# A change to a kernel

A Trainium2 kernel in Tile for eight cores. Each change is traced through the code before it is run; then its result is given, and at the end why.

## The inputs

From the reference program:

~~~python
kernel_name = 'mk_perceiver_d1_seqx_r2_b2b66c'
~~~

The reference program's inputs, by name, type and shape, before any split over the cores:

~~~text
x: bfloat16 [1, 256, 512]
ctx_1024: bfloat16 [1, 25088, 512]
L0_xattn_Wq: bfloat16 [512, 512]
L0_xattn_Wk: bfloat16 [512, 512]
L0_xattn_Wv: bfloat16 [512, 512]
L0_xattn_Wo: bfloat16 [512, 512]
L0_attn_Wqk: bfloat16 [512, 1024]
L0_attn_bqk: bfloat16 [1024]
L0_attn_Wv: bfloat16 [512, 512]
L0_attn_bv: bfloat16 [512]
L0_attn_Wn: bfloat16 [512, 16]
L0_attn_bn: bfloat16 [16]
L0_attn_Wo: bfloat16 [512, 512]
L0_attn_bo: bfloat16 [512]
L0_ffn_w1_w: bfloat16 [2048, 512]
L0_ffn_w1_s: bfloat16 [2048]
L0_ffn_w2_w: bfloat16 [2048, 512]
L0_ffn_w2_s: bfloat16 [2048]
L0_ffn_h1_w: bfloat16 [2048, 2048]
L0_ffn_h1_s: bfloat16 [2048]
L0_ffn_h2_w: bfloat16 [2048, 2048]
L0_ffn_h2_s: bfloat16 [2048]
L0_ffn_w3_w: bfloat16 [512, 2048]
L0_ffn_w3_s: bfloat16 [512]
~~~

## The kernel

This version passes the check below. Lines that stand in the diff are not repeated here, as marked.

~~~python
from contextlib import ExitStack
import numpy as np
import ml_dtypes
from concourse import mybir
import concourse.bass as bass
BF = mybir.dt.bfloat16
F32 = mybir.dt.float32
AF = mybir.ActivationFunctionType
ALU = mybir.AluOpType
ET = mybir.EngineType
ALL = [list(range(8))]
A2A = dict(rearrange="R p S f -> S p R f")
AG = dict(repeat="R p f -> S p R f")
AGC = dict(repeat="R p c t -> S p c R t")
C8 = ("core_a", "core_b", "hbm")
def input_shard_spec():
    return {
        "ctx_1024": (None, C8, None),
        "L0_attn_Wv": (None, C8),
        "L0_attn_bv": (C8,),
        "L0_attn_Wn": (None, C8),
        "L0_attn_bn": (C8,),
        "L0_ffn_w1_w": (C8, None),
        "L0_ffn_w1_s": (C8,),
        "L0_ffn_w2_w": (C8, None),
        "L0_ffn_w2_s": (C8,),
        "L0_ffn_h1_w": (C8, None),
        "L0_ffn_h1_s": (C8,),
        "L0_ffn_h2_w": (C8, None),
        "L0_ffn_h2_s": (C8,),
        "L0_ffn_w3_w": (C8, None),
# ... lines 32 to 38 stand in the diff
    for sg in range(2):
        b = 25 * sg
        for j in range(8):
            for gi in range(2):
                c = {0: 1, 1: 1, 7: 0.5}.get(j, 2)
                due = b - 1.2 if j == 0 else (b + 1.2 if j == 1 else b + 4 * (j - 1) - 0.6)
                if j == 7:
# ... lines 46 to 56 stand in the diff
    pro = [t[2] for t in pend if t[0] < -0.5]
    pend = [t for t in pend if t[0] >= -0.5]
    per = 10.0
    cyc = []
    credit = 8.0
    cur = None
    for n in range(NCYC):
        credit += per
        todo = []
        while True:
            if cur is None:
                for t in pend:
                    if t[1] <= n:
                        cur = [t, 0]
                        pend.remove(t)
                        break
                if cur is None:
                    break
            t, i = cur
            if credit < t[3][i] * 0.5 and t[0] >= n + 1:
                break
            credit -= t[3][i]
            todo.append((t[2], i))
            cur = [t, i + 1] if i + 1 < len(t[3]) else None
        credit = min(credit, 10.0)
        cyc.append(todo)
    tail = []
    if cur:
        tail += [(cur[0][2], i) for i in range(cur[1], len(cur[0][3]))]
    for t in pend:
        tail += [(t[2], i) for i in range(len(t[3]))]
    return pro, cyc, tail
def kernel(tc, ins, outs):
    nc = tc.nc
    with ExitStack() as st, tc.manual_schedule(engines={ET.PE, ET.DVE, ET.Activation, ET.Pool, ET.SP}):
        body(tc, nc, ins, outs, st)
def body(tc, nc, ins, outs, st):
    PS = bass.MemoryType.PSUM
    W = st.enter_context(tc.tile_pool(name="w", bufs=1))
    kvp = st.enter_context(tc.tile_pool(name="kvp", bufs=8))
    small = st.enter_context(tc.tile_pool(name="small", bufs=2))
    spool = st.enter_context(tc.tile_pool(name="sp", bufs=9))
    pm = st.enter_context(tc.tile_pool(name="pm", bufs=2, space=PS))
    st_ps = ExitStack()
    ps = st_ps.enter_context(tc.tile_pool(name="ps", bufs=3, space=PS))
    ident_np = np.eye(128, dtype=np.float32)
    ident_d = nc.inline_tensor(ident_np.astype(ml_dtypes.bfloat16))
    i128 = np.arange(128)
    mask_d = nc.inline_tensor((i128[:, None] <= i128[None, :]).astype(ml_dtypes.bfloat16))
    sel_np = np.zeros((8, 128, 4, 64), dtype=np.float32)
    for r in range(8):
        for f in range(64):
            d = 64 * r + f
            sel_np[r, d % 128, d // 128, f] = 1.0
# ... lines 111 to 117 stand in the diff
    nc.scalar.dma_start(out=ident[:], in_=ident_d[:, :])
    WkT = [W.tile([128, 4, 256], BF, name=f"WkT{h}") for h in range(2)]
    WqT = [W.tile([128, 4, 256], BF, name=f"WqT{h}") for h in range(2)]
    WvT = [W.tile([128, 4, 256], BF, name=f"WvT{h}") for h in range(2)]
    WoT = W.tile([128, 4, 512], BF, name="WoT")
    ctx = ins["ctx_1024"]
    chunk0 = [0, 256, 512, 1024, 1536, 2048, 2560, 3072]
    ntok = [256, 256, 512, 512, 512, 512, 512, 64]
    ctxT = [W.tile([128, 4, ntok[j]], BF, name=f"ctxT{j}") for j in range(8)]
    def loc(t):
        if t < 4:
            return t // 2, (t % 2) * 128
        return 1 + t // 4, (t % 4) * 128
    def tdma(out, in_):
        nc.sync.dma_start(out=out, in_=in_, transpose=True)
    def wload(wt, nm, h):
# ... lines 134 to 142 stand in the diff
    cload(3)
    wload(WkT, "Wk", 1)
    wload(WqT, "Wq", 1)
    wload(WvT, "Wv", 1)
    for j in range(4, 8):
        cload(j)
    tdma(WoT[:], ins["L0_xattn_Wo"][:, :])
    w1T = W.tile([128, 4, 256], BF, name="w1T")
    w2T = W.tile([128, 4, 256], BF, name="w2T")
    h1T = W.tile([128, 16, 256], BF, name="h1T")
    h2T = W.tile([128, 16, 256], BF, name="h2T")
    w3T = W.tile([128, 16, 64], BF, name="w3T")
    tdma(w1T[:], ins["L0_ffn_w1_w"][:, :])
    tdma(w2T[:], ins["L0_ffn_w2_w"][:, :])
    tdma(h1T[:], ins["L0_ffn_h1_w"][:, :])
    tdma(h2T[:], ins["L0_ffn_h2_w"][:, :])
    tdma(w3T[:], ins["L0_ffn_w3_w"][:, :])
    eps = 1e-5
    def layernorm(out, x, P):
        bs = small.tile([128, 6], F32, name="bs")
        ag = small.tile([128, 2], F32, name="ag")
        rs = small.tile([128, 1], F32, name="rs")
        nc.vector.bn_stats(bs[0:P, :], x)
        nc.vector.bn_aggr(ag[0:P, :], bs[0:P, :])
        nc.vector.tensor_scalar(out=ag[0:P, 1:2], in0=ag[0:P, 1:2], scalar1=eps, scalar2=None, op0=ALU.add)
        nc.gpsimd.tensor_tensor(out=rs[0:P, :], in0=ag[0:P, 1:2], in1=mhalf[0:P, :], op=ALU.pow)
        nc.vector.tensor_scalar(out=out, in0=x, scalar1=ag[0:P, 0:1], scalar2=rs[0:P, :], op0=ALU.subtract, op1=ALU.mult)
    wup = W.tile([128, 256], BF, name="wup")
    nc.vector.memset(wup[:], 0.0)
    wps = ps.tile([128, 2, 512], F32, name="wps", tag="s")
    for i in range(18):
        nc.tensor.matmul(wps[:, 0, 0:256], lhsT=wup[:, 0:128], rhs=wup[:], start=True, stop=True)
    hxT = W.tile([128, 4, 256], BF, name="hxT")
    bs = W.tile([128, 2, 6], F32, name="xbs")
    mv = W.tile([128, 2, 2], F32, name="xmv")
    rs = W.tile([128, 2], F32, name="xrs")
    for t in range(2):
        nc.vector.bn_stats(bs[:, t, :], xx[:, t, :])
# ... lines 181 to 194 stand in the diff
    VS = {}
    acc = [W.tile([128, 2, 256], F32, name=f"acc{sg}") for sg in range(2)]
    S = {}
    def do_q(gp):
        for g2 in range(2):
# ... lines 200 to 206 stand in the diff
        qp = live["t"]
        for q in range(4):
            f = (g % 2) * 128 + 32 * q
            nc.tensor.matmul(qp[32 * q:32 * q + 32, :], lhsT=WqT[g // 2][:, c, f:f + 32], rhs=hxT[:, c, :],
                             start=c == 0, stop=c == 3, tile_position=(0, 32 * q), skip_group_check=True)
        if c == 3:
            nc.vector.tensor_copy(qT[:, g, :], qp[:])
    live = {}
    def do_K(sg, gi, j, c):
        n = ntok[j]
        if c == 0:
            live["t"] = pm.tile([128, 512], F32, name="kp", tag="m")
        kp = live["t"]
        for q in range(4):
            nc.tensor.matmul(kp[32 * q:32 * q + 32, 0:n], lhsT=WkT[sg][:, c, gi * 128 + 32 * q:gi * 128 + 32 * q + 32],
                             rhs=ctxT[j][:, c, :], start=c == 0, stop=c == 3, tile_position=(0, 32 * q), skip_group_check=True)
# ... lines 223 to 229 stand in the diff
        if i == 0:
            live["t"] = pm.tile([128, 2, 256], F32, name="vp", tag="m")
        vp = live["t"]
        t2, c = i // 4, i % 4
        j, o = loc(2 * tp + t2)
        for q in range(lo // 32, hi // 32):
            nc.tensor.matmul(vp[32 * q:32 * q + 32, t2, :], lhsT=ctxT[j][:, c, o + 32 * q - lo:o + 32 * q - lo + 32],
                             rhs=WvT[sg][:, c, :], start=c == 0, stop=c == 3,
                             tile_position=(0, 32 * q), skip_group_check=True)
        if i == 4 * nt - 1:
            vt = kvp.tile([128, 2, 256], BF, name="vt", bufs=9)
            VS[sg, tp] = vt
            nc.vector.tensor_copy(vt[lo:hi, 0:nt, :], vp[lo:hi, 0:nt, :])
    def do_AV(sg, qd, k):
        ts = QUADS[sg][qd]
        nt = len(ts)
        if k == 0:
            live["t"] = pm.tile([128, 2, 256], F32, name="ap", tag="m")
        ap = live["t"]
        g2, t2 = k // nt, k % nt
        t = ts[t2]
        lo, hi = (0, 128) if t < 24 else (64 * sg, 64 * sg + 64)
        for i in range(4):
            f = g2 * 128 + 32 * i
            nc.tensor.matmul(ap[32 * i:32 * i + 32, g2, :], lhsT=VS[sg, t // 2][lo:hi, t % 2, f:f + 32],
                             rhs=S[sg, t][lo:hi, i, g2, :], start=t2 == 0, stop=t2 == nt - 1,
                             tile_position=(lo, 32 * i), skip_group_check=True)
# ... lines 257 to 264 stand in the diff
                                        in0=acc[sg][:].rearrange("p g (s t) -> p g s t", s=8),
                                        in1=ap[:].rearrange("p g (s t) -> p g s t", s=8), op=ALU.add)
# ... lines 267 to 272 stand in the diff
        s = spool.tile([128, 4, 2, 256], BF, name="S")
        if t < 24:
            parts = [(sg, 0, 128)]
        else:
            parts = [(0, 0, 64), (1, 64, 64)]
        for u, lo, P in parts:
            S[u, t] = s
        for g2 in range(2):
            for i in range(4):
                for u, lo, P in parts:
                    nc.tensor.matmul(pr[i // 2][lo:lo + P, i % 2, g2 * 256:g2 * 256 + 256],
                                     lhsT=KT[u, g2, j][32 * i:32 * i + 32, o:o + P],
                                     rhs=qT[32 * i:32 * i + 32, 2 * u + g2, :], start=True, stop=True,
                                     tile_position=(32 * i, lo), skip_group_check=True)
        for p in range(2):
# ... lines 288 to 294 stand in the diff
    def o_exchange(sg):
        if sg == 0:
            with tc.collective(replica_groups=ALL, shared_outs=[orecv[0][:]], sems=1) as cc:
                exchange(cc, 0, orecv[0][:].rearrange("p r g t -> p r (g t)"), osend[0][:].rearrange("p r g t -> p r (g t)"), A2A, orecv[0][:])
    def exchange(cc, k, out, inp, pat, whole):
# ... lines 300 to 305 stand in the diff
    nc.sync.dma_start(out=mask[:], in_=mask_d[:, :])
    Wqk = ins["L0_attn_Wqk"]
    aWqk = W.tile([128, 4, 128], BF, name="aWqk")
    bqk = W.tile([128, 1], BF, name="bqk")
    aWo = W.tile([64, 8, 512], BF, name="aWo")
    aWv = W.tile([128, 4, 64], BF, name="aWv")
    abv = W.tile([1, 64], BF, name="abv")
    aWn = W.tile([128, 4, 2], BF, name="aWn")
    abn = W.tile([1, 2], BF, name="abn")
    abo = W.tile([1, 512], BF, name="abo")
    scb = W.tile([128, 8], BF, name="scb")
    s3b = W.tile([128, 64], BF, name="s3b")
    xo = W.tile([32, 512], BF, name="xo")
    sel = W.tile([128, 4, 64], BF, name="sel")
    pid = nc.sync.partition_id()
    for i in range(2):
        nc.sync.dma_start(out=aWqk[:, :, 64 * i:64 * i + 64], in_=Wqk[:, bass.ds(pid * 64 + 512 * i, 64)].rearrange("(c p) f -> p c f", p=128))
        nc.sync.dma_start(out=bqk[64 * i:64 * i + 64, :], in_=ins["L0_attn_bqk"][bass.ds(pid * 64 + 512 * i, 64)].rearrange("(p o) -> p o", o=1))
    nc.sync.dma_start(out=aWv[:], in_=ins["L0_attn_Wv"][:, :].rearrange("(c p) f -> p c f", p=128))
    nc.sync.dma_start(out=abv[:], in_=ins["L0_attn_bv"][:].rearrange("(o f) -> o f", o=1))
    nc.sync.dma_start(out=aWn[:], in_=ins["L0_attn_Wn"][:, :].rearrange("(c p) f -> p c f", p=128))
    nc.sync.dma_start(out=abn[:], in_=ins["L0_attn_bn"][:].rearrange("(o f) -> o f", o=1))
    nc.sync.dma_start(out=aWo[:], in_=ins["L0_attn_Wo"][:, :].rearrange("(c p) f -> p c f", p=64))
    nc.sync.dma_start(out=abo[:], in_=ins["L0_attn_bo"][:].rearrange("(o f) -> o f", o=1))
    for i, k in enumerate(["w1_s", "w2_s", "h1_s", "h2_s"]):
        nc.sync.dma_start(out=scb[:, 2 * i:2 * i + 2], in_=ins["L0_ffn_" + k][:].rearrange("(m p) -> p m", p=128))
    nc.sync.dma_start(out=s3b[:], in_=ins["L0_ffn_w3_s"][:].partition_broadcast(128))
    nc.sync.dma_start(out=xo[:], in_=ins["x"][0, bass.ds(pid * 32, 32), :])
    nc.sync.dma_start(out=sel[:], in_=sel_d[bass.ds(pid * 128, 128), :, :])
    sc32 = W.tile([128, 8], F32, name="sc32")
    b32 = W.tile([128, 1], F32, name="b32")
    ones = W.tile([1, 256], BF, name="ones")
    onesF = W.tile([128, 128], BF, name="onesF")
    epsT = W.tile([128, 1], F32, name="epsT")
# ... lines 340 to 345 stand in the diff
        nc.vector.memset(ones[:], 1.0)
        nc.vector.memset(onesF[:], 1.0 / 512.0)
        nc.vector.memset(epsT[:], 1e-5)
        nc.vector.memset(zer[:], 0.0)
        for h in range(2):
            nc.vector.tensor_copy(Wnr[:, :, 32 * h:32 * h + 32], aWn[:, :, h:h + 1].to_broadcast([128, 4, 32]))
# ... lines 352 to 372 stand in the diff
    tc, nc, W, pm, ins, outs, st = (env[k] for k in ("tc", "nc", "W", "pm", "ins", "outs", "st"))
    pt = st.enter_context(tc.tile_pool(name="pt", bufs=5, space=bass.MemoryType.PSUM, reuse_waits="tile"))
    def bank(shape, nm):
# ... lines 376 to 381 stand in the diff
    eps = 1e-5
    TT, CP, STT = nc.vector.tensor_tensor, nc.vector.tensor_copy, nc.vector.scalar_tensor_tensor
    mm = nc.tensor.matmul
    aT = W.tile([128, 4, 8, 32], BF, name="aT")
# ... lines 386 to 450 stand in the diff
            mm(qps[0:64, :], lhsT=aWqk[:, c, 0:64], rhs=aT[:, c, :, :], start=c == 0, stop=c == 3, tile_position=(0, 0), skip_group_check=True)
            mm(kps[64:128, :], lhsT=aWqk[:, c, 64:128], rhs=aT[:, c, :, :], start=c == 0, stop=c == 3, tile_position=(0, 64), skip_group_check=True)
        akT = W.tile([64, 256], BF, name="akT")
# ... lines 454 to 464 stand in the diff
            for h in range(2):
                dst = (spd[h][:, 0, :], spo[h][:], spd[h][:, 1, :])[blk]
                kl = 128 if blk == 2 else 0
# ... lines 468 to 487 stand in the diff
            for h in range(2):
                mm(cp[32 * h:32 * h + 32, 0:128] if j == 0 else cp[32 * h:32 * h + 32, 128:256],
                   lhsT=av[:, sl, 32 * h:32 * h + 32], rhs=sb(h),
                   start=j < 2, stop=j != 1, skip_group_check=True, tile_position=(0, 32 * h))
# ... lines 492 to 554 stand in the diff
~~~

## The check

Each version is built for the chip and then run in the instruction-level simulator with its race detector on. The run must end, and the outputs must be finite and agree with the reference within bounds. A version can fail by a data race, a semaphore race, a deadlock, NaN or inf, wrong values, a read of memory that it has not written, or a refusal by the build. The simulator fills memory that was never written with NaN and refuses most reads of bytes that still belong to an earlier tile. Tile gives a tile its slot at its first write; tiles of one tag take their slots in the order in which the code first writes them, while other ready work may be reordered; a deadlock over slots is found when the kernel is built. The race detector takes semaphore waits and drains, with what follows from them, as order. Queue order serves between TensorE's matmuls and transposes, except in the row-tile case below; on another engine it does not order a compute instruction's write after an earlier compute instruction's read, whatever the distance. It also counts as data races, when nothing orders them, two engines on one PSUM bank and 32-partition quadrant, reads included; two matmuls from different row tiles of one tiling mode into one bank and quadrant; and two Pool instructions in which different Q7 cores both read or both write the same 16 partitions, the cores being counted from each operand's start partition. A wait on an engine's compute instruction covers its earlier compute instructions. Most reads of SBUF or PSUM bytes last written under another tensor's name are refused, padding included.

## Change 1, to the kernel above

~~~diff
--- before.py
+++ after.py
@@ -32,7 +32,7 @@
         "L0_ffn_w3_s": (C8,),
     }
 QUADS = [[(0, 1, 2, 3), (4, 5, 6, 7), (8, 9, 10, 11), (12, 13, 14, 15), (16, 17, 18, 19), (20, 21, 22, 23, 24)],
-         [(0, 1, 2, 3, 24), (4, 5, 6, 7), (8, 9, 10, 11), (12, 13, 14, 15), (16, 17, 18, 19), (20, 21, 22), (23,)]]
+         [(0, 1, 2, 3, 24), (4, 5, 6, 7), (8, 9, 10, 11), (12, 13, 14, 15), (16, 17, 18, 19), ]]
 NCYC = 49
 def plan():
     pend = []
@@ -46,11 +46,12 @@
                     due = 22.6
                 pend.append((due + 0.1 * gi, -99, ("K", sg, gi, j), [c] * 4))
         for tp in range(13):
-            pend.append((b + 4 * (tp // 2) + 4.4 if tp < 12 else 26.5, -99, ("V", sg, tp), [1] * (8 if tp < 12 else 4)))
+            pend.append((min(b + 4 * (tp // 2) + 4.4, 47.0) if tp < 12 else 26.5, -99, ("V", sg, tp), [1] * (8 if tp < 12 else 4)))
         for qd, ts in enumerate(QUADS[sg]):
             hi = max(t for t in ts if t < 24 or sg == 0) + 1
-            rel = b + hi + (0 if (sg, qd) == (1, 5) else 1)
-            pend.append((b + hi + 2.6, rel, ("AV", sg, qd), [1] * (2 * len(ts))))
+            pend.append((b + hi + 2.6, b + hi + 1, ("AV", sg, qd), [1] * (2 * len(ts))))
+    pend.append((48.5, 47, ("INJ",), [1] * 4))
+    pend.append((48.6, 48, ("AVF",), [1] * 6))
     for g in (2, 3):
         pend.append((20.0 + 0.1 * g, -99, ("Q", g), [1] * 4))
     pend.sort(key=lambda t: (t[0], t[2]))
@@ -111,7 +112,7 @@
     sel_d = nc.inline_tensor(sel_np.reshape(1024, 4, 64).astype(ml_dtypes.bfloat16))
     mhalf = W.tile([128, 1], F32, name="mhalf")
     nc.gpsimd.memset(mhalf[:], -0.5)
-    xx = W.tile([128, 2, 512], BF, name="xx")
+    xx = W.tile([128, 2, 512], BF, name="xx", tag="xx")
     for t in range(2):
         nc.sync.dma_start(out=xx[:, t, :], in_=ins["x"][0, t * 128:(t + 1) * 128, :])
     ident = W.tile([128, 128], BF, name="ident")
@@ -134,9 +135,9 @@
         tdma(wt[h][:], ins["L0_xattn_" + nm][256 * h:256 * h + 256, :])
     def cload(j):
         tdma(ctxT[j][:], ctx[0, chunk0[j]:chunk0[j] + ntok[j], :])
-    wload(WqT, "Wq", 0)
     wload(WkT, "Wk", 0)
     cload(0)
+    wload(WqT, "Wq", 0)
     cload(1)
     wload(WvT, "Wv", 0)
     cload(2)
@@ -181,14 +182,16 @@
         nc.vector.bn_aggr(mv[:, t, :], bs[:, t, :])
     nc.vector.tensor_scalar(out=rs[:], in0=mv[:, :, 1], scalar1=eps, scalar2=None, op0=ALU.add)
     nc.gpsimd.tensor_tensor(out=rs[:], in0=rs[:], in1=mhalf[:].to_broadcast([128, 2]), op=ALU.pow)
-    hx = W.tile([128, 2, 512], BF, name="hx")
+    hx = W.tile([128, 2, 512], BF, name="hx", tag="hx")
     for t in range(2):
         nc.vector.tensor_scalar(out=hx[:, t, :], in0=xx[:, t, :], scalar1=mv[:, t, 0:1], scalar2=rs[:, t:t + 1], op0=ALU.subtract, op1=ALU.mult)
-    def hx_T():
-        for t in range(2):
-            tp = pm.tile([128, 4, 128], BF, name="tp", tag="m")
-            for c in range(4):
-                nc.tensor.transpose(tp[:, c, :], hx[:, t, c * 128:(c + 1) * 128], ident[:])
+    def hx_T(t):
+        tp = pm.tile([128, 4, 128], BF, name="tp", tag="m")
+        for c in range(4):
+            nc.tensor.transpose(tp[:, c, :], hx[:, t, c * 128:(c + 1) * 128], ident[:])
+        if t:
+            nc.scalar.activation(hxT[:, :, t * 128:(t + 1) * 128], tp[:], AF.Identity)
+        else:
             nc.vector.tensor_copy(hxT[:, :, t * 128:(t + 1) * 128], tp[:])
     qT = W.tile([128, 4, 256], BF, name="qT")
     KT = {}
@@ -200,7 +203,10 @@
             qp = pm.tile([128, 256], F32, name="qp", tag="m")
             for c in range(4):
                 nc.tensor.matmul(qp[:], lhsT=WqT[gp][:, c, g2 * 128:(g2 + 1) * 128], rhs=hxT[:, c, :], start=c == 0, stop=c == 3)
-            nc.vector.tensor_copy(qT[:, 2 * gp + g2, :], qp[:])
+            if g2:
+                nc.scalar.activation(qT[:, 2 * gp + g2, :], qp[:], AF.Identity)
+            else:
+                nc.vector.tensor_copy(qT[:, 2 * gp + g2, :], qp[:])
     def do_Q(g, c):
         if c == 0:
             live["t"] = pm.tile([128, 256], F32, name="qp", tag="m")
@@ -223,7 +229,10 @@
         if c == 3:
             kt = kvp.tile([128, 512], BF, name="kt", bufs=8)
             KT[sg, gi, j] = kt
-            nc.vector.tensor_copy(kt[:, 0:n], kp[:, 0:n])
+            if sg == 0 and j == 0:
+                nc.scalar.activation(kt[:, 0:n], kp[:, 0:n], AF.Identity)
+            else:
+                nc.vector.tensor_copy(kt[:, 0:n], kp[:, 0:n])
     def do_V(sg, tp, i):
         nt = 2 if tp < 12 else 1
         lo, hi = (0, 128) if tp < 12 else (64 * sg, 64 * sg + 64)
@@ -257,8 +266,8 @@
         if k == 2 * nt - 1:
             if qd == 0:
                 nc.vector.tensor_copy(acc[sg][:], ap[:])
-            elif qd == len(QUADS[sg]) - 1:
-                if sg == 0:
+            elif sg == 0 and qd == len(QUADS[sg]) - 1:
+                if True:
                     for wt in (WoT, w1T, w2T, h1T, h2T, w3T):
                         nc.vector.tensor_copy(osend[0][:, 0, 0, 0:1], wt[:, 0, 0:1])
                 nc.vector.tensor_tensor(out=osend[sg][:].rearrange("p s g t -> p g s t"),
@@ -267,6 +276,33 @@
                 o_exchange(sg)
             else:
                 nc.vector.tensor_tensor(out=acc[sg][:], in0=acc[sg][:], in1=ap[:], op=ALU.add)
+    fin = []
+    aa = W.tile([128, 2, 2, 256], BF, name="aa", tag="xx")
+    ahi, alo = aa[:, 0], aa[:, 1]
+    def do_INJ(k):
+        if k == 0:
+            nc.vector.tensor_copy(ahi, acc[1][:])
+            nc.vector.tensor_tensor(out=alo, in0=acc[1][:], in1=ahi, op=ALU.subtract)
+            fin.extend(pm.tile([128, 256], F32, name="fin", tag="m") for _ in range(2))
+        for i in range(4):
+            nc.tensor.matmul(fin[k % 2][32 * i:32 * i + 32, :], lhsT=ident[:, 32 * i:32 * i + 32],
+                             rhs=(ahi, alo)[k // 2][:, k % 2, :], start=k < 2, stop=False,
+                             tile_position=(0, 32 * i), skip_group_check=True)
+    def do_AVF(k):
+        t, g2 = 20 + k // 2, k % 2
+        for i in range(4):
+            f = g2 * 128 + 32 * i
+            nc.tensor.matmul(fin[g2][32 * i:32 * i + 32, :], lhsT=VS[1, t // 2][:, t % 2, f:f + 32],
+                             rhs=S[1, t][:, i, g2, :], start=False, stop=t == 23,
+                             tile_position=(0, 32 * i), skip_group_check=True)
+    def o_final():
+        for g2 in range(2):
+            o = osend[1][:, :, g2, :]
+            i = fin[g2][:].rearrange("p (s t) -> p s t", s=8)
+            if g2:
+                nc.scalar.activation(o, i, AF.Identity)
+            else:
+                nc.vector.tensor_copy(o, i)
     def do_scores(sg, t):
         j, o = loc(t)
         pr = [ps.tile([128, 2, 512], F32, name="sc", tag="s") for _ in range(2)]
@@ -288,7 +324,7 @@
             nc.scalar.activation(s[:, 2 * p:2 * p + 2, :, :], pr[p][:].rearrange("p i (g q) -> p i g q", g=2),
                                  AF.Sigmoid, scale=float(32 ** -0.5))
     def run(task, i):
-        {"K": do_K, "V": do_V, "AV": do_AV, "Q": do_Q}[task[0]](*task[1:], i)
+        {"K": do_K, "V": do_V, "AV": do_AV, "Q": do_Q, "INJ": do_INJ, "AVF": do_AVF}[task[0]](*task[1:], i)
     osend = [W.tile([128, 8, 2, 32], BF, name=f"osend{sg}") for sg in range(2)]
     orecv = [W.tile([128, 8, 2, 32], BF, name=f"orecv{sg}") for sg in range(2)]
     oT = [W.tile([128, 2, 32], BF, name=f"oT{sg}") for sg in range(2)]
@@ -300,6 +336,11 @@
         inc = cc.remote_dma_broadcast_einops(out, inp, remote_sem=cc.sems[k], **pat)
         cc.wait_inc(cc.sems[k], inc, acquire=[whole])
     def o_reduce(sg):
+        if sg == 1:
+            with nc.allow_low_precision("bf16 sum result"):
+                for g2 in range(2):
+                    nc.vector.tensor_reduce(out=oT[sg][:, g2, :], in_=orecv[sg][:, :, g2, :].rearrange("p r t -> p t r"), axis=mybir.AxisListType.X, op=ALU.add)
+            return
         with nc.allow_low_precision("bf16 sum result"):
             nc.vector.tensor_reduce(out=oT[sg][:], in_=orecv[sg][:].rearrange("p r g t -> p g t r"), axis=mybir.AxisListType.X, op=ALU.add)
     mask = W.tile([128, 128], BF, name="mask")
@@ -340,6 +381,33 @@
     zer = W.tile([128, 128], BF, name="zer")
     Wnr = W.tile([128, 4, 64], BF, name="Wnr")
     bnr = W.tile([1, 64], BF, name="bnr")
+    WoC = W.tile([128, 4, 512], BF, name="WoC")
+    aWoC = W.tile([64, 8, 512], BF, name="aWoC")
+    aboC = W.tile([1, 512], BF, name="aboC")
+    xoh = W.tile([32, 512], BF, name="xoh")
+    xol = W.tile([32, 512], BF, name="xol")
+    xof = W.tile([32, 512], F32, name="xof", tag="hx")
+    wm = W.tile([128, 16], F32, name="wm")
+    def centre(step):
+        if step < 4:
+            nc.vector.tensor_reduce(out=wm[:, step:step + 1], in_=WoT[:, step, :], axis=mybir.AxisListType.X, op=ALU.add)
+            nc.vector.tensor_scalar(out=wm[:, step:step + 1], in0=wm[:, step:step + 1], scalar1=1.0 / 512.0, scalar2=None, op0=ALU.mult)
+            nc.gpsimd.tensor_scalar(out=WoC[:, step, :], in0=WoT[:, step, :], scalar1=wm[:, step:step + 1], scalar2=None, op0=ALU.subtract)
+        elif step < 12:
+            k = step - 4
+            nc.vector.tensor_reduce(out=wm[0:64, step:step + 1], in_=aWo[:, k, :], axis=mybir.AxisListType.X, op=ALU.add)
+            nc.vector.tensor_scalar(out=wm[0:64, step:step + 1], in0=wm[0:64, step:step + 1], scalar1=1.0 / 512.0, scalar2=None, op0=ALU.mult)
+            nc.gpsimd.tensor_scalar(out=aWoC[:, k, :], in0=aWo[:, k, :], scalar1=wm[0:64, step:step + 1], scalar2=None, op0=ALU.subtract)
+        elif step == 12:
+            nc.vector.tensor_reduce(out=wm[0:1, 12:13], in_=abo[:], axis=mybir.AxisListType.X, op=ALU.add)
+            nc.vector.tensor_scalar(out=wm[0:1, 12:13], in0=wm[0:1, 12:13], scalar1=1.0 / 512.0, scalar2=None, op0=ALU.mult)
+            nc.gpsimd.tensor_scalar(out=aboC[:], in0=abo[:], scalar1=wm[0:1, 12:13], scalar2=None, op0=ALU.subtract)
+        else:
+            nc.vector.tensor_reduce(out=wm[0:32, 13:14], in_=xo[:], axis=mybir.AxisListType.X, op=ALU.add)
+            nc.vector.tensor_scalar(out=wm[0:32, 13:14], in0=wm[0:32, 13:14], scalar1=1.0 / 512.0, scalar2=None, op0=ALU.mult)
+            nc.gpsimd.tensor_scalar(out=xof[:], in0=xo[:], scalar1=wm[0:32, 13:14], scalar2=None, op0=ALU.subtract)
+            nc.gpsimd.tensor_copy(xoh[:], xof[:])
+            nc.gpsimd.tensor_tensor(out=xol[:], in0=xof[:], in1=xoh[:], op=ALU.subtract)
     def tail_consts():
         nc.vector.tensor_copy(sc32[:], scb[:])
         nc.vector.tensor_copy(b32[:], bqk[:])
@@ -352,21 +420,29 @@
             nc.vector.tensor_copy(bnr[:, 32 * h:32 * h + 32], abn[:, h:h + 1].to_broadcast([1, 32]))
         nc.vector.tensor_tensor(out=w3T[:], in0=w3T[:], in1=s3b[:].rearrange("p (o f) -> p o f", o=1).to_broadcast([128, 16, 64]), op=ALU.mult)
     pro, cyc, tail = plan()
-    hx_T()
-    for t in pro:
-        for i in range(4):
-            run(t, i)
+    assert pro == [("K", 0, 0, 0), ("K", 0, 1, 0)], pro
+    for i in range(4):
+        run(pro[0], i)
+    hx_T(0)
+    hx_T(1)
+    for i in range(4):
+        run(pro[1], i)
     do_q(0)
     for n in range(NCYC):
         do_scores(n // 25, n % 25)
         for t, i in cyc[n]:
             run(t, i)
-        if n == 30:
+        if n == 29:
             tail_consts()
+        if 30 <= n < 44:
+            centre(n - 30)
         if n == 38:
             o_reduce(0)
     for t, i in tail:
         run(t, i)
+    do_AVF(6)
+    do_AVF(7)
+    o_final()
     st_ps.close()
     tail_body(locals())
 def tail_body(env):
@@ -376,6 +452,7 @@
         return pt.tile(shape, F32, name=nm, tag="t")
     osend, orecv, oT, o_reduce, exchange = (env[k] for k in ("osend", "orecv", "oT", "o_reduce", "exchange"))
     WoT, w1T, w2T, h1T, h2T, w3T = (env[k] for k in ("WoT", "w1T", "w2T", "h1T", "h2T", "w3T"))
+    WoC, aWoC, aboC, xoh, xol = (env[k] for k in ("WoC", "aWoC", "aboC", "xoh", "xol"))
     aWqk, aWv, abv, abo, aWo, Wnr, bnr, ones, onesF, zer, sc32, b32, xo, sel, mask, ident, epsT, wup = (
         env[k] for k in ("aWqk", "aWv", "abv", "abo", "aWo", "Wnr", "bnr", "ones", "onesF", "zer", "sc32", "b32", "xo",
                          "sel", "mask", "ident", "epsT", "wup"))
@@ -386,65 +463,75 @@
     fT = W.tile([128, 4, 8, 32], BF, name="fT")
     rT = W.tile([128, 4, 8, 32], BF, name="rT")
     crecv = W.tile([64, 8, 32], BF, name="crecv")
-    hall = [[W.tile([128, 8, 2, 128], BF, name=f"hall{l}{h}") for h in range(2)] for l in range(3)]
+    hall = [[[W.tile([128, 8, 128], BF, name=f"hall{l}{h}{m}") for m in range(2)] for h in range(2)] for l in range(3)]
     yall = [W.tile([128, 8, 64], BF, name=f"yall{h}") for h in range(2)]
     dps = pt.tile([128, 512], F32, name="dps", tag="d", bufs=1)
     def warm(k):
         for _ in range(k):
             mm(dps[:, 0:128], lhsT=wup[:, 0:128], rhs=wup[:, 0:128], start=True, stop=True)
-    shared = [orecv[1], aT, crecv, fT, rT] + [t for l in hall for t in l] + yall
+    shared = [orecv[1], aT, crecv, fT, rT] + [t for l in hall for h in l for t in h] + yall
     with tc.collective(replica_groups=ALL, shared_outs=[t[:] for t in shared], sems=len(shared)) as cc:
         sem = {id(t): k for k, t in enumerate(shared)}
         def xch(whole, out, inp, pat):
             exchange(cc, sem[id(whole)], out, inp, pat, whole[:])
         xch(orecv[1], orecv[1][:].rearrange("p r g t -> p r (g t)"), osend[1][:].rearrange("p r g t -> p r (g t)"), A2A)
-        x1p = pm.tile([128, 4, 32], F32, name="x1p", tag="m")
-        mm(x1p[:].rearrange("p d t -> p (d t)"), lhsT=zer[:], rhs=zer[:], start=True, stop=False, skip_group_check=True)
+        def zeroed(nm):
+            p = bank([128, 4, 32], nm)
+            mm(p[:].rearrange("p d t -> p (d t)"), lhsT=zer[:], rhs=zer[:], start=True, stop=False, skip_group_check=True)
+            return p
+        def add(p, d, w, r, last=False):
+            mm(p[:, d, :], lhsT=w[..., d * 128:(d + 1) * 128], rhs=r, start=False, stop=last, skip_group_check=True)
+        x1p = zeroed("x1p")
         for d in range(4):
-            mm(x1p[:, d, :], lhsT=xo[:, d * 128:(d + 1) * 128], rhs=ident[0:32, 0:32], start=False, stop=False, skip_group_check=True)
+            add(x1p, d, xoh, ident[0:32, 0:32])
+            add(x1p, d, xol, ident[0:32, 0:32])
             for k in range(2):
-                mm(x1p[:, d, :], lhsT=WoT[:, k, d * 128:(d + 1) * 128], rhs=oT[0][:, k, :], start=False, stop=False, skip_group_check=True)
+                add(x1p, d, WoC[:, k, :], oT[0][:, k, :])
         warm(20)
         o_reduce(1)
-        for d in range(4):
-            for k in range(2):
-                mm(x1p[:, d, :], lhsT=WoT[:, 2 + k, d * 128:(d + 1) * 128], rhs=oT[1][:, k, :], start=False, stop=k == 1, skip_group_check=True)
+        for k in range(2):
+            for d in range(4):
+                add(x1p, d, WoC[:, 2 + k, :], oT[1][:, k, :], k == 1)
         junk = W.tile([128, 1], F32, name="junk")
         def prefetch(func):
             nc.scalar.activation(junk[:], epsT[:], func)
         def ln_T(src, nm, extra=None):
-            x = W.tile([128, 4, 32], F32, name="x" + nm)
-            xb = W.tile([128, 4, 32], BF, name="xb" + nm)
-            if extra is None:
-                CP(xb[:], src)
-                CP(x[:], src)
-            else:
-                TT(out=xb[:], in0=src, in1=extra, op=ALU.add)
-                TT(out=x[:], in0=src, in1=extra, op=ALU.add)
-            xc = W.tile([128, 4, 32], F32, name="xc" + nm)
             sq = W.tile([128, 4, 32], BF, name="sq" + nm)
             hs = W.tile([128, 4, 32], BF, name="hs" + nm)
             sd = W.tile([128, 32], F32, name="sd" + nm)
-            mp = bank([128, 32], "mp")
-            warm(3)
-            for c in range(4):
-                mm(mp[:], lhsT=onesF[:], rhs=xb[:, c, :], start=c == 0, stop=c == 3)
-            warm(6)
-            b = lambda ap: ap.rearrange("p (o t) -> p o t", o=1).to_broadcast([128, 4, 32])
-            TT(out=xc[:], in0=x[:], in1=b(mp[:]), op=ALU.subtract)
-            TT(out=sq[:], in0=xc[:], in1=xc[:], op=ALU.mult)
+            if extra is None:
+                xc = src
+                nc.scalar.activation(sq[:], xc, AF.Square)
+            else:
+                x = W.tile([128, 4, 32], F32, name="xres" + nm)
+                xc = x[:]
+                TT(out=xc, in0=src, in1=extra, op=ALU.add)
+                TT(out=sq[:], in0=xc, in1=xc, op=ALU.mult)
             vp = bank([128, 32], "vp")
+            warm(4)
             for c in range(4):
                 mm(vp[:], lhsT=onesF[:], rhs=sq[:, c, :], start=c == 0, stop=c == 3)
             nc.scalar.activation(sd[:], vp[:], AF.Sqrt, bias=epsT[:])
             nc.vector.reciprocal(sd[:], sd[:])
-            TT(out=hs[:], in0=xc[:], in1=b(sd[:]), op=ALU.mult)
-            return x, xb, hs
+            b = lambda ap: ap.rearrange("p (o t) -> p o t", o=1).to_broadcast([128, 4, 32])
+            TT(out=hs[:], in0=xc, in1=b(sd[:]), op=ALU.mult)
+            return hs
         prefetch(AF.Sqrt)
-        x1, x1b, hs1 = ln_T(x1p[:], "a")
+        hs1 = ln_T(x1p[:], "a")
+        x1c = W.tile([128, 4, 32], F32, name="x1c")
+        CP(x1c[:], x1p[:])
         prefetch(AF.Exp)
         xch(aT, aT[:], hs1[:], AGC)
-        warm(26)
+        xfp = bank([128, 4, 32], "xfp")
+        mm(xfp[:].rearrange("p d t -> p (d t)"), lhsT=zer[:], rhs=zer[:], start=True, stop=False, skip_group_check=True)
+        for d in range(4):
+            add(xfp, d, xo, ident[0:32, 0:32])
+            add(xfp, d, abo, ones[:, 0:32])
+            for k in range(4):
+                add(xfp, d, WoT[:, k, :], oT[k // 2][:, k % 2, :], k == 3)
+        xf = W.tile([128, 4, 32], F32, name="xf")
+        CP(xf[:], xfp[:])
+        warm(16)
         qps = bank([128, 256], "qps")
         kps = bank([128, 256], "kps")
         for c in range(4):
@@ -454,11 +541,10 @@
         aqT = W.tile([64, 256], BF, name="aqT")
         nc.vector.tensor_scalar(out=aqT[:], in0=qps[0:64, :], scalar1=b32[0:64, :], scalar2=None, op0=ALU.add)
         nc.scalar.activation(akT[:], kps[64:128, :], AF.Identity, bias=b32[64:128, :])
-        vps = pm.tile([128, 2, 64], F32, name="vps", tag="m")
-        for s in range(2):
-            for c in range(4):
-                mm(vps[:, s, :], lhsT=aT[:, c, 4 * s:4 * s + 4, :].rearrange("p r t -> p (r t)"), rhs=aWv[:, c, :], start=c == 0, stop=False)
-            mm(vps[:, s, :], lhsT=ones[:, 0:128], rhs=abv[:], start=False, stop=True)
+        np_ = pm.tile([64, 256], F32, name="np_", tag="m")
+        for c in range(4):
+            mm(np_[:], lhsT=Wnr[:, c, :], rhs=aT[:, c, :, :], start=c == 0, stop=False)
+        mm(np_[:], lhsT=bnr[:], rhs=ones[:], start=False, stop=True)
         spd = [bank([128, 2, 128], f"spd{h}") for h in range(2)]
         spo = [bank([128, 128], f"spo{h}") for h in range(2)]
         for blk in range(3):
@@ -468,20 +554,21 @@
                 ql = 0 if blk == 0 else 128
                 mm(dst, lhsT=akT[32 * h:32 * h + 32, kl:kl + 128], rhs=aqT[32 * h:32 * h + 32, ql:ql + 128],
                    start=True, stop=True, skip_group_check=True, tile_position=(32 * h, 0))
-        np_ = pm.tile([64, 256], F32, name="np_", tag="m")
-        for c in range(4):
-            mm(np_[:], lhsT=Wnr[:, c, :], rhs=aT[:, c, :, :], start=c == 0, stop=False)
-        mm(np_[:], lhsT=bnr[:], rhs=ones[:], start=False, stop=True)
+        vps = pm.tile([128, 2, 64], F32, name="vps", tag="m")
+        for s in range(2):
+            for c in range(4):
+                mm(vps[:, s, :], lhsT=aT[:, c, 4 * s:4 * s + 4, :].rearrange("p r t -> p (r t)"), rhs=aWv[:, c, :], start=c == 0, stop=False)
+            mm(vps[:, s, :], lhsT=ones[:, 0:128], rhs=abv[:], start=False, stop=True)
         av = W.tile([128, 2, 64], BF, name="av")
         en = W.tile([64, 256], F32, name="en")
         asd = [W.tile([128, 2, 128], BF, name=f"asd{h}") for h in range(2)]
         aso = [W.tile([128, 128], BF, name=f"aso{h}") for h in range(2)]
-        CP(av[:], vps[:])
         mk = mask[:].rearrange("p (o t) -> p o t", o=1).to_broadcast([128, 2, 128])
+        nc.scalar.activation(en[:], np_[:], AF.Exp, scale=-1.0)
         for h in range(2):
             TT(out=asd[h][:], in0=spd[h][:], in1=mk, op=ALU.mult)
             nc.scalar.activation(aso[h][:], spo[h][:], AF.Identity)
-        nc.scalar.activation(en[:], np_[:], AF.Exp, scale=-1.0)
+        nc.scalar.activation(av[:], vps[:], AF.Identity)
         prefetch(AF.Sqrt)
         cp = pm.tile([64, 256], F32, name="cp", tag="m")
         for j, (sl, sb) in enumerate(((0, lambda h: asd[h][:, 0, :]), (0, lambda h: aso[h][:]), (1, lambda h: asd[h][:, 1, :]))):
@@ -492,63 +579,66 @@
         csend = W.tile([64, 8, 32], BF, name="csend")
         TT(out=csend[:].rearrange("p s t -> p (s t)"), in0=cp[:], in1=en[:], op=ALU.mult)
         xch(crecv, crecv[:], csend[:], A2A)
-        x2p = pm.tile([128, 4, 32], F32, name="x2p", tag="m")
-        mm(x2p[:].rearrange("p d t -> p (d t)"), lhsT=zer[:], rhs=zer[:], start=True, stop=False, skip_group_check=True)
+        x2p = zeroed("x2p")
         for d in range(4):
-            mm(x2p[:, d, :], lhsT=abo[:, d * 128:(d + 1) * 128], rhs=ones[:, 0:32], start=False, stop=False, skip_group_check=True)
+            add(x2p, d, aboC, ones[:, 0:32])
         warm(16)
-        for d in range(4):
-            for k in range(8):
-                mm(x2p[:, d, :], lhsT=aWo[:, k, d * 128:(d + 1) * 128], rhs=crecv[:, k, :], start=False, stop=k == 7, skip_group_check=True)
-        x2, x2b, hs2 = ln_T(x2p[:], "f", extra=x1[:])
+        for k in range(8):
+            for d in range(4):
+                add(x2p, d, aWoC[:, k, :], crecv[:, k, :], k == 7)
+        hs2 = ln_T(x2p[:], "f", extra=x1c[:])
         prefetch(AF.Silu)
         xch(fT, fT[:], hs2[:], AGC)
+        xgp = zeroed("xgp")
+        for k in range(8):
+            for d in range(4):
+                add(xgp, d, aWo[:, k, :], crecv[:, k, :], k == 7)
+        x2b = W.tile([128, 4, 32], BF, name="x2b")
+        TT(out=x2b[:], in0=xgp[:], in1=xf[:], op=ALU.add)
         xch(rT, rT[:], x2b[:], AGC)
-        warm(24)
+        warm(10)
         hid = {}
+        def send(l, h, m, ho):
+            xch(hall[l][h][m], hall[l][h][m][:], ho[:], AG)
         def glu(h):
-            pa = [bank([128, 2, 128], f"pg{i}") for i in range(2)]
-            for i, w in enumerate((w1T, w2T)):
-                for m in range(2):
+            for m in range(2):
+                pa = [bank([128, 128], f"pg{i}") for i in range(2)]
+                for i, w in enumerate((w1T, w2T)):
                     for c in range(4):
-                        mm(pa[i][:, m, :], lhsT=w[:, c, m * 128:(m + 1) * 128], rhs=fT[:, c, 4 * h:4 * h + 4, :], start=c == 0, stop=c == 3)
-            ho = W.tile([128, 2, 128], BF, name=f"ho0{h}")
-            for m in range(2):
+                        mm(pa[i][:], lhsT=w[:, c, m * 128:(m + 1) * 128], rhs=fT[:, c, 4 * h:4 * h + 4, :], start=c == 0, stop=c == 3)
+                ho = W.tile([128, 128], BF, name=f"ho0{h}{m}")
                 g1 = W.tile([128, 128], F32, name=f"g1{h}{m}")
-                nc.scalar.activation(g1[:], pa[0][:, m, :], AF.Silu, scale=sc32[:, m:m + 1])
-                STT(out=ho[:, m, :], in0=pa[1][:, m, :], scalar=sc32[:, 2 + m:3 + m], in1=g1[:], op0=ALU.mult, op1=ALU.mult)
+                nc.scalar.activation(g1[:], pa[0][:], AF.Silu, scale=sc32[:, m:m + 1])
+                STT(out=ho[:], in0=pa[1][:], scalar=sc32[:, 2 + m:3 + m], in1=g1[:], op0=ALU.mult, op1=ALU.mult)
+                send(0, h, m, ho)
             if h == 1:
                 prefetch(AF.Gelu)
-            hid[0, h] = ho
-        def send(l, h):
-            xch(hall[l][h], hall[l][h][:].rearrange("p r m t -> p r (m t)"), hid[l, h][:].rearrange("p m t -> p (m t)"), AG)
         def layer(l, h, wT, si):
-            ho = W.tile([128, 2, 128], BF, name=f"ho{l}{h}")
             for m in range(2):
+                ho = W.tile([128, 128], BF, name=f"ho{l}{h}{m}")
                 pp = bank([128, 128], f"pp{m}")
-                for k in range(16):
-                    mm(pp[:], lhsT=wT[:, k, m * 128:(m + 1) * 128], rhs=hall[l - 1][h][:, k // 2, k % 2, :], start=k == 0, stop=k == 15)
-                nc.scalar.activation(ho[:, m, :], pp[:], AF.Gelu, scale=sc32[:, si + m:si + m + 1])
-            hid[l, h] = ho
+                for kk in range(16):
+                    k = (kk % 8) * 2 + kk // 8
+                    mm(pp[:], lhsT=wT[:, k, m * 128:(m + 1) * 128], rhs=hall[l - 1][h][k % 2][:, k // 2, :], start=kk == 0, stop=kk == 15)
+                nc.scalar.activation(ho[:], pp[:], AF.Gelu, scale=sc32[:, si + m:si + m + 1])
+                send(l, h, m, ho)
         def last(h):
             yp = pm.tile([128, 64], F32, name="yp", tag="m")
             for c in range(4):
                 mm(yp[:], lhsT=rT[:, c, 4 * h:4 * h + 4, :].rearrange("p r t -> p (r t)"), rhs=sel[:, c, :], start=c == 0, stop=False)
-            for k in range(16):
-                mm(yp[:], lhsT=hall[2][h][:, k // 2, k % 2, :], rhs=w3T[:, k, :], start=False, stop=k == 15)
+            for kk in range(16):
+                k = (kk % 8) * 2 + kk // 8
+                mm(yp[:], lhsT=hall[2][h][k % 2][:, k // 2, :], rhs=w3T[:, k, :], start=False, stop=kk == 15)
             yo = W.tile([128, 64], BF, name=f"yo{h}")
             CP(yo[:], yp[:])
             xch(yall[h], yall[h][:], yo[:], AG)
             nc.sync.dma_start(out=outs[0][0, h * 128:(h + 1) * 128, :], in_=yall[h][:].rearrange("p r f -> p (r f)"))
         for h in range(2):
             glu(h)
-            send(0, h)
-        warm(16)
+        warm(12)
         for h in range(2):
             layer(1, h, h1T, 4)
-            send(1, h)
         for h in range(2):
             layer(2, h, h2T, 6)
-            send(2, h)
         for h in range(2):
             last(h)
~~~

### Trace

1. Hunks, in order.
- `QUADS[1]` ends after tile 19; `plan` caps V dues at 47.0, makes AV release `b + hi + 1`, adds `INJ` and `AVF`.
- `xx` gets tag "xx"; `hx` gets tag "hx"; the Wq load moves after `cload(0)`.
- `hx_T(t)` and `do_q` copies are split between VectorE and ScalarE; the first `do_K` copies go to ScalarE.
- `do_AV`: only sg 0 finishes through `osend`; sg 1 copies qd 0 into `acc[1]` and adds every later qd into it.
- New `do_INJ`, `do_AVF`, `o_final`: `aa` (tag "xx"), two `fin` tiles in pm tag "m", `osend[1]`.
- `o_reduce(1)` becomes two reduces.
- New `centre`: `WoC`, `aWoC`, `aboC`, `xoh`, `xol`, `xof` (tag "hx"), `wm`, on VectorE and Pool.
- Main loop: prologue reordered, `tail_consts` at 29, `centre` at 30 to 43, final AVF calls.
- Tail: `x1p` and `x2p` move to tag "t"; new `xfp`, `xgp`; `ln_T` drops the mean; `hall` is split by m; `np_` precedes `vps`.

2. Plan coverage. sg 1 AV covers 0–19 and 24. `t, g2 = 20 + k // 2, k % 2` with k 0..7 covers 20–23 in both halves. Six AVF items need S up to t=22 (n=47); release is 48. Calls 6 and 7 use t=23, whose scores are at n=48, before the calls after the loop. `pro` has dues -1.2 and -1.1 only, as the next K is at 1.2, so the assert holds.

3. Could another pm tile be wanted while both `fin` tiles are held? Both pm slots belong to `fin` from INJ to `o_final`. INJ has due 48.5, release 47. Every K, V and AV due is below that: the largest are V 10 and 11 at 47.0 and AV qd 4 at 25+20+2.6=47.6, release 46. The planner takes the first task of the sorted list whose release is met and finishes it before the next, so all precede INJ. Only AVF follows, and it allocates nothing. `acc[1]` is likewise complete before `tensor_copy(ahi, acc[1][:])`.

4. Ring slots. S has 9 slots. Tasks with due below n+1 are forced in cycle n. qd 3 (n=37..40) is due 43.6, so it is issued in n=43; slot 37 is wanted again at n=46. qd 4 starts at n=41, whose slot would be wanted at 50, past the end. The shared tile of n=24 is read by sg 1 qd 0, due 31.6, and a slot that qd 0 frees is wanted at n=33. For vt, also 9: V(1,11) is the 26th tile and wants the slot of V(1,2), read by qd 1 due 35.6. V(1,12), the 14th, is read by 31.6, before V(1,8) wants a slot. No slot cycle remains.

5. `fin` accumulation. k=0,1 have `start=k < 2`, one per separate bank, writing all 256 columns in four 32-partition column tiles. k=2,3 add `alo`; AVF adds with start False and stop at t=23. All contract over 128 rows, so the row tile is always 0. The Trainium skill's PSUM page clears bits per bank and quadrant, and each quadrant gets its own start. `ident` reproduces `ahi + alo`, nearly the fp32 sum. VS and S for t 20–23 are written on all 128 partitions, as tp 10, 11 and t < 24 take the full-range branches.

6. `o_final` reads `fin[0]` on VectorE and `fin[1]` on ScalarE: two banks, no collision. Together they write all of `osend[1]`, under its own name, before the tail sends it.

7. Shared tags. `xx` and `aa` are both 2048 bytes; the last read of `xx` is the `hx` tensor_scalar, long before INJ. `hx` is 2048 and `xof` is 512 fp32 = 2048; `hx` is last read by the prologue transposes. `aa` is written through `ahi` and `alo` before matmuls read it; `xof[:]` is written before `xoh` reads it. Both successors read only what they wrote.

8. `centre`: for each step VectorE writes one `wm` column (over exactly the rows used) and scales it, then Pool reads it. Columns differ by step. All Pool operands start at partition 0, so each core keeps its 16 partitions; none is in PSUM. Reduce outputs are fp32; the bf16 `o_reduce(1)` remains under `allow_low_precision`. Source DMAs are tracked by Tile.

9. Space. The new `centre` tiles alone add 4096+8192+1024+2048+64=15424, so a total is needed. Bytes per partition, small tiles rounded to 32:
- through `wup`, with ident and `xx`: 66848;
- `hxT`, statistics, `hx`, `qT`, `acc`: 77216;
- `osend`, `orecv`, `oT`, mask: 81824;
- attention constants: 94496; through `bnr`: 96256; the new tiles: 111680;
- kt 8192 and vt 9216: 129088; S 36864: 165952;
- `aT`, `fT`, `rT`, `crecv`: 172608; `hall` 24576 and `yall` 2048: 199232;
- ln tiles, `x1c`, `xf`, `x2b`, junk: 202336; attention tiles 4352: 206688;
- `ho` 12×256 and `g1` 4×512: 211808; `yo` 256: 212064.

The unused `layernorm` tiles in `small` would add at most 192 if counted. The SBUF page of the Trainium skill gives 224−16 KiB, about 208 KiB. It fits by about 0.7 KiB; the two shared tags save 4096, without which it would not.

10. PSUM: pm 2 + ps 3×2 = 8 banks; later pm 2 + pt 5 + dps 1 = 8. Tag "t" order: x1p, vp, xfp, qps, kps, spd0, spd1, spo0, spo1, x2p, vp, xgp, pg... spd0 and spd1 reuse vp and x1p, whose last readers, the Sqrt activation and `CP(x1c[:], x1p[:])`, are already issued; spo0 reuses xfp after `xf`; spo1 reuses qps after `aqT` or kps after `akT`; pg pairs reuse tiles read earlier. In pm, np_ and vps follow `fin`, and cp follows np_ after `en`. No wait points at a later instruction.

11. Does ScalarE's Square of `x1p` collide with VectorE? `hs` depends on `sd`, from `vp`, from `sq`, so the reads are ordered; `x1c` follows on VectorE. No TT has two PSUM inputs; for example, x1p is paired with sd, x2p with x1c, xgp with xf.

12. Arithmetic. Centring weight columns over 512 outputs and centring x makes `x1p` mean-free, so variance alone suffices. x2 uncentred is xo + abo + Wo·o + aWo·c, which is `xf + xgp`; centred is `x1c + aboC + aWoC·c`. `add` uses `w[..., ...]`, also on whole tiles such as `xoh`; whether tile indexing takes an Ellipsis is not shown, a small build risk. The K=32 and K=1 operands start at row 0, as xo and abo did.

13. FFN. `k = (kk % 8) * 2 + kk // 8` visits 0,2,..14 then 1,3,..15; operand `hall[..][k % 2][:, k // 2, :]` pairs chunk 2r+m with rank r, half m, matching `wT[:, k]`. `shared` has 5+12+2=19 entries, each its own semaphore, each exchanged once. The AG pattern on [128,128] to [128,8,128] is the form `yall` uses. `rT` is sent after `x2b`, which does not need `fT`. The body of `exchange` is partly left out; every core runs the same order.

14. Prologue: K(0,0,0) needs no hxT; pm slots go kp, tp0, tp1, kp in turn, each evacuated by an issued copy. hxT halves are disjoint and both precede `do_q`.

15. No certain fault was found. The riskiest access is the injected `fin` pair holding both pm slots, closed by the due 48.5 against a largest other due of 47.6; next come the narrow SBUF margin and the Ellipsis indexing. The forecast is a pass.

Verdict before the run: it passes the check (chance of passing: 80 in 100).

### Result

The version passed the check.

## Why change 1 passed

A near version deadlocked:

~~~text
concourse.bass_interp.DeadlockException: Deadlock detected!
Tile xf_3206 (needed by I-3207, InstTensorTensor from kernel.py::508) is waiting for a slot of tag 'xf' (without tag= or offset=, a tile's tag is its name) of pool 'w' (bufs=1); all of that tag's slots are held by xf_3066.
If the tiles on a line above must be live at the same time, raise bufs= for their tag or give some of them another tag.
Core 0, ins I-3208, InstTensorTensor from kernel.py::509 deadlocked waiting for instruction I-3207, InstTensorTensor from kernel.py::508 to complete in instruction I-3208
[cut]
~~~

From that version to this one:

~~~diff
--- before.py
+++ after.py
@@ -504,5 +504,5 @@
                 nc.scalar.activation(sq[:], xc, AF.Square)
             else:
-                x = W.tile([128, 4, 32], F32, name="x" + nm)
+                x = W.tile([128, 4, 32], F32, name="xres" + nm)
                 xc = x[:]
                 TT(out=xc, in0=src, in1=extra, op=ALU.add)
~~~

The tightest place was a tile name inside pool `w`. That pool has `bufs=1`, and the message states the rule: a tile without `tag=` or `offset=` takes its name as its tag, so two such live tiles of one name cannot both have a slot there.

The change creates the residual explicitly, `xf = W.tile([128, 4, 32], F32, name="xf")`, writes it with `CP(xf[:], xfp[:])` before `aT` is read, and reads it late, in `TT(out=x2b[:], in0=xgp[:], in1=xf[:], op=ALU.add)`. Between those two lines stands `hs2 = ln_T(x2p[:], "f", extra=x1c[:])`, which makes its own tile from `nm`.

In the near version that tile was `name="x" + nm`, which for `nm="f"` is also "xf". Its first write, `TT(out=xc, in0=src, in1=extra, op=ALU.add)`, waits for the slot held by the first `xf`. The slot is released only after the `x2b` read, which the code issues later on the same VectorE queue. The message names exactly this: one `xf` waits while another holds every slot, and the following TensorTensor waits behind it.

With `name="xres" + nm` the tile is "xresf", a tag of its own. The kernel before the change also used `"x" + nm`, but had no separate `xf` tile, so the name was unique there.

On a chip. No chip run of this version is shown, and a pass in the simulator leaves that open.

The trace in hindsight. The forecast was right, but the place that nearly broke was never examined. Step 10 checked slot order for the PSUM pools and step 9 summed the bytes of `w`; no step compared the names of tiles in `w`, where bufs is 1. Step 15 calls the `fin` pair the riskiest access; that risk is real and its closing by due times (48.5 against 47.6) holds, yet the name of the `ln_T` residual was closer to failure.

Step 14 stands: "pm slots go kp, tp0, tp1, kp in turn" is the order in which the code writes those tiles. One remark of step 13 is false: the body of `exchange` is not left out, since both of its lines, the `remote_dma_broadcast_einops` call and the `cc.wait_inc`, stand in the diff; the rest of that step does not depend on it.

The pass settles the Ellipsis doubt of step 12 and the SBUF fit of step 9 for the build.

To carry over. When a change adds or renames a tile in a pool with one buffer, list every name built from a string there, such as `"x" + nm`, and check that no two tiles whose lifetimes overlap end up with the same name.
